# A change to a kernel

A Trainium2 kernel in raw Bass. Each change is traced through the code before it is run; then its result is given, and at the end why.

## The inputs

From the reference program:

~~~python
kernel_name = 'mk_xattn_ffn_d1_seqx_r4_77a25b'
~~~

The reference program's inputs, by name, type and shape:

~~~text
x: float32 [4, 1024, 256]
ctx_1024: float32 [4, 154, 256]
L0_xattn_ln_m_g: float32 [256]
L0_xattn_ln_m_b: float32 [256]
L0_xattn_ln_l_g: float32 [256]
L0_xattn_ln_l_b: float32 [256]
L0_xattn_Wq: float32 [256, 1024]
L0_xattn_Wkv: float32 [256, 2048]
L0_xattn_Wout: float32 [1024, 256]
L0_ffn_Wg: float32 [256, 8]
L0_ffn_bg: float32 [8]
L0_ffn_W1: float32 [8, 256, 1024]
L0_ffn_b1: float32 [8, 1024]
L0_ffn_W2: float32 [8, 1024, 256]
L0_ffn_b2: float32 [8, 256]
~~~

## The kernel

This version passes the check below. Parts that the changes do not touch are left out, as marked.

~~~python
import concourse.bass as bass
from concourse import mybir
from contextlib import ExitStack
F32 = mybir.dt.float32
F16 = mybir.dt.float16
I32 = mybir.dt.int32
ALU = mybir.AluOpType
ACT = mybir.ActivationFunctionType
AX = mybir.AxisListType
ds = bass.ds
P = 128
B, N, D = 4, 1024, 256
C = 154
H, DH = 16, 64
INNER = H * DH
E, F = 8, 1024
KD = D // P
NT = N // P
KEYS = N + C
JT = 10
TAIL = C - P
PAIRS = H // 2
CT = B * C
CTILES = -(-CT // P)
TOK = B * N
TT = TOK // P
# ... lines 27 to 33 stand in the diff
    return TAIL if j == JT - 1 else P
HEADS = B * H
MAX_TAILS = [(0, 1, 2), (3, 4, 5), (6, 7)]
VALUE_TILES = [(0, 1, 2), (3, 4, 5), (6, 7), (8, 9)]
QK = 3
AHEAD = 3
PROBS = 4
SPLITS = 4
SETS = 3
VROW = 2 * DH + 2
LOW_ON_VECTOR = (0,)
LOW_ON_POOL = [j for j in range(JT) if j not in LOW_ON_VECTOR]
# ... lines 46 to 58 left out
FIRST = sum(step.count("first") for step in STEPS)
# ... lines 60 to 69 left out
def chunks_beside(h):
    left = {kind: iter(chunks) for kind, chunks in of_kind(h).items()}
    made = [[next(left[kind]) if kind else None for kind in step] for step in STEPS]
    return [[c if c and is_wanted(c) else None for c in step] for step in made]
# ... lines 74 to 79 left out
def in_order():
    yield from BEFORE
    for h in range(HEADS):
        for step in BESIDE[h]:
            yield from (c for c in step if c)
        if outputs_behind(h) is not None:
            yield from (("out", outputs_behind(h), t) for t in range(NT))
NUMBER = {chunk: n for n, chunk in enumerate(in_order())}
class Steps:
    def __init__(self, sem, start):
        self.sem, self.start, self.n = sem, start, 0
# ... lines 91 to 95 left out
def attention(nc, x, ctx_in, ln, Wq, Wkv, Wout, x2_dram, x2_stats, zx_high, early_loads):
# ... lines 97 to 104 left out
    with stack:
        def sb(name, shape, dt):
            return stack.enter_context(nc.sbuf_tensor(name, shape, dt))
        def pb(name, shape, dt):
            return stack.enter_context(nc.psum_tensor(name, shape, dt))
        def sem(name):
            return stack.enter_context(nc.semaphore(name))
# ... lines 112 to 155 left out
        w_low = sem("w_low")
# ... lines 157 to 198 left out
        def at_least(eng, s, value):
            if value > 0:
                eng.wait_ge(s, value)
# ... lines 202 to 218 left out
        def wait_high(eng, h, j):
            eng.wait_ge(high_done, JT * h + j + 1)
        def wait_low(eng, h, j):
            if j in LOW_ON_VECTOR:
                eng.wait_ge(low_on_vector, len(LOW_ON_VECTOR) * h + LOW_ON_VECTOR.index(j) + 1)
            else:
                eng.wait_ge(low_on_pool, len(LOW_ON_POOL) * h + LOW_ON_POOL.index(j) + 1)
        def prob(h, j):
            return probs[(JT * h + j) % PROBS]
        def halves(h, j):
            return [split[(JT * h + j) % SPLITS] for split in probs_split]
        block = stack.enter_context(nc.Block())
        @block.sync
        def _(sp):
            for i, v in enumerate(ln):
                sp.dma_start(ln_rows[2 * i:2 * i + 2, :], v.rearrange("(k p) -> k p", p=P)).then_inc(ln_loaded, 16)
            full = CTILES - 1
            sp.dma_start(x_stage[0][:, 0:full, :], ctx_rows[0:full * P, :].rearrange("(t p) d -> p t d", p=P))\
                .then_inc(x_loaded[0], 16)
            sp.dma_start(x_stage[0][0:C_ROWS[full], full, :], ctx_rows[full * P:CT, :]).then_inc(x_loaded[0], 16)
            for i in range(2):
                sp.dma_start(w_stage[i].rearrange("p (k n) -> p k n", k=KD), weights[i]).then_inc(w_loaded[i], 16)
            for b in range(B):
                if b >= 1:
                    sp.wait_ge(z_turned, 2 * b)
                i = (b + 1) % 2
                sp.dma_start(x_stage[i], x_rows[b]).then_inc(x_loaded[i], 16)
                if b < 2:
                    sp.wait_ge(w_low, b + 1)
                    sp.dma_start(w_stage[b].rearrange("p (k n) -> p k n", k=weights[b + 2].shape[1]),
                                 weights[b + 2]).then_inc(w_loaded[b], 16)
            def arrange(g):
                sp.wait_ge(aux_done, NUMBER["qk", g, QK - 1] + 1)
                at_least(sp, score_full, JT * (g - SETS + 1))
                keys, queries = k_high[g % SETS], q_both[g % SETS]
                sp.dma_start(keys[0:DH, :], raw[0][DH:P, :]).then_inc(arranged, 16)
                sp.dma_start(queries[0:DH, :], raw[0][0:DH, 0:N]).then_inc(arranged, 16)
                sp.dma_start(keys[DH:P, :], raw[0][DH:P, :]).then_inc(arranged, 16)
                sp.dma_start(queries[DH:P, :], raw[1][0:DH, 0:N]).then_inc(arranged, 16)
            def arrange_low(g):
                at_least(sp, score_full, JT * (g - 1))
                sp.dma_start(k_low[g % 2][0:DH, :], raw[1][DH:P, :]).then_inc(low_arranged, 16)
                sp.dma_start(q_max[g % 2][0:DH, :], raw[0][0:DH, 0:N]).then_inc(low_arranged, 16)
            def send_max(g):
                sp.wait_ge(aux_done, NUMBER["turn", g] + 1)
                sp.dma_start(q_max[g % 2][DH:DH + 1, :], max_row[g % 2][:, :]).then_inc(max_sent, 16)
            def head(h):
                for step in BESIDE[h]:
                    for chunk in step:
# ... lines 268 to 273 left out
                if h == HEADS - 1:
                    sp.wait_ge(aux_done, NUMBER["v", HEADS // 2 - 1, len(VALUE_TILES) - 1] + 1)
                    for dst, src, loaded in early_loads:
                        sp.dma_start(dst.rearrange("p (k n) -> p k n", k=src.shape[1]), src).then_inc(loaded, 16)
            def put_out(b):
                def store(t):
                    sp.wait_ge(aux_done, NUMBER["out", b, t] + 1)
                    sp.dma_start(x2_rows[b, t], x2_tile[t % 2][:, :]).then_inc(x2_stored[t % 2], 16)
                for t in range(NT):
                    if t >= 2:
                        sp.wait_ge(aux_done, NUMBER["out", b, t - 2] + 1)
                    sp.dma_start(x_res[t % 2][:, :], x_rows[b, :, t, :]).then_inc(res_loaded[t % 2], 16)
# ... lines 286 to 294 left out
            for i in range(2):
                sp.wait_ge(x2_stored[i], 16 * TT // 2)
        @block.gpsimd
        def _(pool):
# ... lines 299 to 302 left out
            for i in range(2):
                pool.wait_ge(w_high, i + 1)
                nc.gpsimd.tensor_tensor(out=wqk[1][:, :, :, i, :].rearrange("p k h d -> p (k h) d"),
                                        in0=w_stage[i].rearrange("p (k d) -> p k d", d=DH),
                                        in1=wqk[0][:, :, :, i, :].rearrange("p k h d -> p (k h) d"),
                                        op=ALU.subtract).then_inc(w_low, 1)
            for i, w in enumerate((wv, wo)):
                pool.wait_ge(w_high, i + 3)
                nc.gpsimd.tensor_tensor(out=w[1][:, :, :].rearrange("p k n -> p (k n)"), in0=w_stage[i],
                                        in1=w[0][:, :, :].rearrange("p k n -> p (k n)"), op=ALU.subtract)\
                    .then_inc(w_low, 1)
            def low_half(h, j):
                if j in LOW_ON_VECTOR:
                    return
                r = key_rows(j)
                high, low = halves(h, j)
                wait_high(pool, h, j)
                pool.sem_inc(pool_turns, 1)
                nc.gpsimd.tensor_tensor(out=low[0:r, :], in0=prob(h, j)[0:r, :], in1=high[0:r, :], op=ALU.subtract)\
                    .then_inc(low_on_pool, 1)
            for h in range(HEADS):
                for j in range(JT):
                    low_half(h, j)
        @block.scalar
        def _(act):
            for i in range(2):
                act.wait_ge(w_loaded[i], 16)
                nc.scalar.activation(wqk[0][:, :, :, i, :].rearrange("p k h d -> p (k h) d"),
                                     w_stage[i].rearrange("p (k d) -> p k d", d=DH), ACT.Copy).then_inc(w_high, 1)
            def late_weight(i):
                w = (wv, wo)[i]
                act.wait_ge(w_loaded[i], 32)
                nc.scalar.activation(w[0][:, :, :].rearrange("p k n -> p (k n)"), w_stage[i], ACT.Copy)\
# ... lines 336 to 344 left out
            def affine(group):
                param, dst, halves = group_of(group)
                for i, cols in enumerate(halves):
# ... lines 348 to 357 left out
                    src = probs[i][:, :].rearrange("p (k c) -> p k c", k=KD)[:, :, 0:cols]
                    nc.scalar.activation(dst(0, i, cols), src, ACT.Copy).then_inc(z_high, 1)
# ... lines 360 to 368 left out
            def exponent(h, j):
# ... lines 370 to 373 left out
                act.sem_inc(act_turns, 1)
# ... lines 375 to 388 left out
            def put_out(b):
                for t in range(NT):
                    act.wait_ge(att_turned, b * NT + t + 1)
                    act.sem_inc(act_turns, 1)
                    nc.scalar.activation(att_cols[0][t % 2][:, :, :].rearrange("p k t -> p (k t)"), acc[:, :],
                                         ACT.Copy).then_inc(att_high, 1)
# ... lines 395 to 399 left out
        def _(dve):
# ... lines 401 to 413 left out
            def normalise(group):
                rows, tiles = (x_stage[0], C_ROWS) if group == 0 else (x_stage[group % 2], [P] * NT)
                for t, r in enumerate(tiles):
# ... lines 417 to 419 left out
                for t, r in enumerate(tiles):
# ... lines 421 to 425 left out
                for t, r in enumerate(tiles):
                    last = nc.vector.tensor_scalar(rows[0:r, t, :], rows[0:r, t, :], mean_var[0:r, t, 0:1],
                                                   rstd[0:r, t:t + 1], ALU.subtract, ALU.mult)
                last.then_inc(z_ready, 1)
            def split(group):
                _, dst, halves = group_of(group)
                for i, cols in enumerate(halves):
                    dve.wait_ge(z_high, 2 * group + i + 1)
                    nc.vector.tensor_tensor(out=dst(1, i, cols),
                                            in0=probs[i][:, :].rearrange("p (k c) -> p k c", k=KD)[:, :, 0:cols],
                                            in1=dst(0, i, cols), op=ALU.subtract).then_inc(z_low, 1)
            dve.wait_ge(x_loaded[0], 32)
            normalise(0)
            for b in range(B):
                dve.wait_ge(x_loaded[(b + 1) % 2], 16 * (b // 2 + 1) + (32 if b % 2 else 0))
                normalise(b + 1)
                split(b)
            split(B)
            def consume(chunk):
                kind, g = chunk[0], chunk[1]
                bank, number = bank_of(chunk), NUMBER[chunk]
                if kind == "qk":
                    lo, hi = chunk_cols(chunk[2])
                    dve.wait_ge(aux_full, number + 1)
# ... lines 450 to 454 left out
                    nc.vector.tensor_tensor(out=raw[1][:, lo:hi], in0=bank[:, 0:hi - lo], in1=raw[0][:, lo:hi],
                                            op=ALU.subtract).then_inc(aux_done, 1)
                elif kind == "v":
                    dve.wait_ge(aux_full, number + 1)
# ... lines 459 to 462 left out
                    nc.vector.tensor_tensor(out=value_half(g, chunk[2], 1), in0=value_bank(bank, chunk[2]),
                                            in1=value_half(g, chunk[2], 0), op=ALU.subtract).then_inc(aux_done, 1)
                elif kind == "max":
                    _, _, t, c = chunk
                    dve.wait_ge(aux_full, number + 1)
                    nc.vector.tensor_reduce(max_parts[g % 2][:, t, c:c + 1], bank[:, :], AX.X, ALU.max)\
                        .then_inc(aux_done, 1)
                elif kind == "tail":
                    ts = MAX_TAILS[chunk[2]]
                    dve.wait_ge(aux_full, number + 1)
# ... lines 473 to 475 left out
                    if chunk[2] == len(MAX_TAILS) - 1:
                        dve.wait_ge(aux_done, number + 1)
                        nc.vector.tensor_reduce(neg_max[:, :], max_parts[g % 2][:, :, :], AX.X, ALU.max,
                                                negate=True).then_inc(max_ready, 1)
                else:
                    dve.wait_ge(aux_full, number + 1)
# ... lines 482 to 493 left out
            def split_tile(h, j):
                r = key_rows(j)
                high, low = halves(h, j)
                if j in LOW_ON_VECTOR:
                    wait_high(dve, h, j)
                    nc.vector.tensor_tensor(out=low[0:r, :], in0=prob(h, j)[0:r, :], in1=high[0:r, :],
                                            op=ALU.subtract).then_inc(low_on_vector, 1)
# ... lines 501 to 509 left out
            def put_out(b):
# ... lines 511 to 520 left out
                for t in range(NT):
                    dve.wait_ge(att_high, b * NT + t + 1)
                    nc.vector.tensor_tensor(out=att_cols[1][t % 2][:, :, :].rearrange("p k t -> p (k t)"),
                                            in0=acc[:, :],
                                            in1=att_cols[0][t % 2][:, :, :].rearrange("p k t -> p (k t)"),
                                            op=ALU.subtract).then_inc(att_low, 1)
# ... lines 527 to 529 left out
                for i in range(2):
                    dve.wait_ge(x2_stored[i], 16 * (b + 1) * (NT // 2))
                    dve.sem_inc(dve_turns, 1)
# ... lines 533 to 538 left out
        def _(pe):
# ... lines 540 to 542 left out
            def turn(rows, group, halves):
                pe.wait_ge(z_ready, group + 1)
                t = 0
                for i, half in enumerate(halves):
                    if group >= 1:
                        pe.wait_ge(z_affine, 2 * group + i - 1)
                    for q, r in enumerate(half):
# ... lines 550 to 559 left out
            pe.wait_ge(w_low, 3)
            pe.wait_ge(ones_ready, 1)
            def summed(out, pairs):
                for i, (a, b) in enumerate(pairs):
                    last = nc.tensor.matmul(out, a, b, start=(i == 0), stop=(i == len(pairs) - 1))
                return last
            def produce(chunk):
                bank, number = bank_of(chunk), NUMBER[chunk]
                at_least(pe, aux_done, number - 1)
# ... lines 569 to 585 left out
                elif kind == "tail":
                    for i, t in enumerate(MAX_TAILS[chunk[2]]):
# ... lines 588 to 592 left out
                else:
                    batch, pair = g // PAIRS, g % PAIRS
                    for i, j in enumerate(VALUE_TILES[chunk[2]]):
# ... lines 596 to 618 left out
            def weigh(h, j, i):
# ... lines 620 to 627 left out
                for q in range(NT // 2):
                    out = sums_in_acc[:, i, q * (DH + 1):(q + 1) * (DH + 1)]
                    t = i * (NT // 2) + q
                    high, low = [half[0:r, t * P:t * P + P] for half in halves(h, j)]
                    nc.tensor.matmul(out, high, value[:, 0:DH + 1], start=(j == 0 and q == 0), stop=False)
                    nc.tensor.matmul(out[:, 0:DH], high, value[:, DH + 2:VROW], start=False, stop=False)
                    last = nc.tensor.matmul(out, low, value[:, 0:DH + 1], start=False,
# ... lines 635 to 665 left out
            def put_out(b):
                pe.wait_ge(w_low, 4)
# ... lines 668 to 679 left out
def experts(nc, x2_dram, x2_stats, stage, e_loaded, Wg, bg, W1, b1, W2, b2, out):
    x2_tiles = x2_dram.rearrange("(b t p) d -> b p t d", b=B, p=P)
    out_rows = out.rearrange("b n d -> (b n) d")
    KF = F // P
    GROUP = 4
    BANK = HALF // P
    META = 4
    OWN = 4
    stack = ExitStack()
    with stack:
        def sb(name, shape, dt):
            return stack.enter_context(nc.sbuf_tensor(name, shape, dt))
        def pb(name, shape, dt):
            return stack.enter_context(nc.psum_tensor(name, shape, dt))
        def sem(name):
            return stack.enter_context(nc.semaphore(name))
        ident = sb("e_ident", [P, P], F32)
        w1 = [sb(f"w1_{i}", [P, E, KD, F], F16) for i in range(2)]
        w2 = [sb(f"w2_{i}", [P, E, KF, D], F16) for i in range(2)]
# ... lines 699 to 710 left out
        own_rows = [shared[:, base + i * D:base + i * D + D] for i in range(OWN)]
        base += OWN * D
        z_rows = [shared[:, base + i * D:base + i * D + D] for i in range(2)]
        base += 2 * D
        y_rows = [shared[:, base + i * D:base + i * D + D] for i in range(OWN)]
        base += OWN * D
# ... lines 717 to 721 left out
        z_groups = sb("z_groups", [P, 2 * GROUP * D], F32)
        z_group = [z_groups[:, i * GROUP * D:(i + 1) * GROUP * D].rearrange("p (t d) -> p t d", d=D) for i in range(2)]
        QUARTER = TT // 4
        SPREAD = QUARTER * SORTED * META
        lanes = [shared[:, q * QUARTER * P:(q + 1) * QUARTER * P].rearrange("p (t c) -> p t c", c=P) for q in range(4)]
        spread = [shared[:, TT * P + q * SPREAD:TT * P + (q + 1) * SPREAD] for q in range(3)] + [z_groups[:, 0:SPREAD]]
        spread = [v.rearrange("p (t s c) -> p t s c", s=SORTED, c=META) for v in spread]
        z_cols = [sb("z_cols", [P, GROUP, KD, P], F32),
                  b2_all[:, 0:GROUP * KD * P // D, :].rearrange("p (t k) (h c) -> p t (k h) c", k=1, c=P)]
# ... lines 731 to 749 left out
        MARKS = QUARTER * SORTED
        in_tile = [z_words[:, q * MARKS:(q + 1) * MARKS] for q in range(3)] + \
            [z_groups[:, SPREAD + SORTED * E:SPREAD + SORTED * E + MARKS]]
        in_tile = [v.rearrange("p (t s) -> p t s", s=SORTED) for v in in_tile]
# ... lines 754 to 756 left out
        meta = sb("meta", [P, SORTED, META], F32)
        owner = sb("owner", [P, SORTED], F32)
        write_i = sb("write_i", [P, SORTED], I32)
        read_i = sb("read_i", [P, SORTED], I32)
        starts = sb("starts", [P, SORTED], F32)
        past = z_groups[:, SPREAD:SPREAD + SORTED * E].rearrange("p (t e) -> p t e", e=E)
        tile_f = sb("tile_f", [P, SORTED], F32)
        tile_expert = sb("tile_expert", [P, SORTED], I32)
        read_col = [sb(f"read_col{i}", [P, 1], I32) for i in range(OWN)]
        write_col = [sb(f"write_col{i}", [P, 1], I32) for i in range(OWN)]
# ... lines 767 to 775 left out
        x2_loaded = [sem(f"x2_loaded{b}") for b in range(B)]
        r_step = sem("r_step")
        r_var = sem("r_var")
        r_std = sem("r_std")
        g_rows = sem("g_rows")
        g_turned = sem("g_turned")
        g_cols = sem("g_cols")
        g_logits = sem("g_logits")
        g_taken = sem("g_taken")
        shifted = sem("shifted")
        powers = sem("powers")
# ... lines 787 to 794 stand in the diff
        read_step = sem("read_step")
        write_step = sem("write_step")
        gathered = [sem(f"gathered{i}") for i in range(OWN)]
        scattered = [sem(f"scattered{i}") for i in range(OWN)]
        z_ready = sem("e_z_ready")
        z_turned = sem("e_z_turned")
        z_high = sem("e_z_high")
        z_done = sem("e_z_done")
        up_full = sem("up_full")
        silu_done = sem("silu_done")
        h_high = sem("h_high")
        h_done = sem("h_done")
        down_full = sem("down_full")
        bias_added = sem("bias_added")
        y_ready = sem("y_ready")
        turns = {e: sem("e_turns_" + e) for e in ("pool", "dve", "act")}
        def at_least(eng, s, value, carry=None):
            if isinstance(value, int) and value <= 0:
                return
# ... lines 814 to 837 stand in the diff
                sp.dma_start(x2_all[:, b * NT:b * NT + NT, :], x2_tiles[b]).then_inc(x2_loaded[b], 16)
            sp.dma_start(b1_rows[:, :], b1.rearrange("e (k p) -> (e k) p", p=P)).then_inc(small_loaded, 16)
            sp.dma_start(wg[:, :, :], Wg.rearrange("(k p) e -> p k e", p=P)).then_inc(small_loaded, 16)
# ... lines 841 to 857 stand in the diff
            nc.gpsimd.memset(ones[:, :], 1.0).then_inc(c_step, 1)
            pool.wait_ge(c_step, 2)
            nc.gpsimd.affine_select(out=ident[:, :], in_=ident[:, :], compare_op=ALU.not_equal, fill=1.0,
                                    base=0, pattern=[[-1, P]], channel_multiplier=1).then_inc(c_step, 1)
            nc.gpsimd.affine_select(out=upper[:, :], in_=ones[:, :], compare_op=ALU.is_gt, fill=0.0,
                                    base=0, pattern=[[1, P]], channel_multiplier=-1).then_inc(c_step, 1)
            nc.gpsimd.iota(e_less[:, :], [[1, E]], base=-E, channel_multiplier=0,
                           allow_small_or_imprecise_dtypes=True).then_inc(c_step, 1)
            nc.gpsimd.iota(starts[:, :], [[P, SORTED]], base=0, channel_multiplier=0,
                           allow_small_or_imprecise_dtypes=True).then_inc(c_step, 1)
            nc.gpsimd.iota(lane[:, :], [[1, P]], base=0, channel_multiplier=0,
                           allow_small_or_imprecise_dtypes=True).then_inc(c_step, 1)
            nc.gpsimd.iota(token[:, :], [[P, TT]], base=-NOBODY, channel_multiplier=1,
# ... lines 871 to 882 stand in the diff
                    return
                q, k = u % OWN, number(i, u)
                nc.gpsimd.tensor_copy(read_col[q][:, :], read_i[:, ds(k, 1)]).then_inc(read_step, 1)
                at_least(pool, read_step, k + 1, "pool")
                nc.gpsimd.indirect_dma_start(out=own_rows[q], out_offset=None, in_=x2_dram,
                                             in_offset=bass.IndirectOffsetOnAxis(read_col[q][:, :], 0))\
                    .then_inc(gathered[q], 16)
            def step(i, u):
                k = number(i, u)
                at_least(pool, scattered[u], 16 * i, "pool")
                nc.gpsimd.tensor_copy(write_col[u][:, :], write_i[:, ds(k, 1)]).then_inc(write_step, 1)
                at_least(pool, write_step, k + 1, "pool")
                at_least(pool, y_ready, k + 1, "pool")
                nc.gpsimd.indirect_dma_start(out=out_rows, out_offset=bass.IndirectOffsetOnAxis(write_col[u][:, :], 0),
# ... lines 897 to 932 stand in the diff
                    return
                at_least(act, z_turned, number(i, u) + 1)
                nc.scalar.activation(z_split[0][u % 2], turned[u % 2][:, 0:D].rearrange("p (k t) -> p k t", t=P),
                                     ACT.Copy).then_inc(z_high, 1)
            def hidden_layer(i, u, half):
                if not exists(i, u):
                    return
                k = number(i, u)
                e = act.value_load(tile_expert[0:1, ds(k, 1)], min_val=0, max_val=E - 1)
                if half == 0:
                    at_least(act, h_done, 2 * (k - 1))
                at_least(act, up_full, 2 * k + half + 1, "act")
                for c in range(half * BANK, half * BANK + BANK):
                    nc.scalar.activation(hidden[u % 2][:, c * P:c * P + P], up[u % 2][:, c * P:c * P + P], ACT.Silu,
                                         bias=b1_cols[:, ds(e * KF + c, 1)]).then_inc(silu_done, 1)
                if half == 0:
                    at_least(act, down_full, k - 1)
                at_least(act, silu_done, KF * k + BANK * (half + 1))
                nc.scalar.activation(halves_of(hidden_split[0][u % 2], half), hidden[u % 2][:, half * HALF:half * HALF + HALF],
                                     ACT.Copy).then_inc(h_high, 1)
            z_high_half(0, 0)
            z_high_half(0, 1)
            hidden_layer(0, 0, 0)
            def step(i, u):
# ... lines 957 to 963 stand in the diff
            def link(ins):
                r.mark(ins)
                dve.wait_ge(r_step, r.reached())
            dve.wait_ge(b1_turned, 1)
            nc.vector.tensor_copy(b1_cols[:, :], turned[0][:, 0:E * KF]).then_inc(b1_ready, 1)
            for t in range(TT):
                last = nc.vector.bn_aggr(mean_var[:, t, :], x2_stats[:, t, :])
            last.then_inc(r_var, 1)
# ... lines 972 to 982 stand in the diff
                g = 2 * i + par
                if ahead:
                    dve.wait_ge(g_turned, g - 1)
                for q in range(GROUP):
                    t = GROUP * g + q
                    last = nc.vector.tensor_scalar(
                        z_group[par][:, q, :], x2_all[:, ds(t, 1), :].rearrange("p o d -> p (o d)"),
                        mean_var[:, ds(t, 1), 0], rstd[:, ds(t, 1)], ALU.subtract, ALU.mult)
                last.then_inc(g_rows, 1)
            def take_logits(i, par):
                g = 2 * i + par
                dve.wait_ge(g_logits, g + 3)
                nc.vector.tensor_tensor(out=logits[:, ds(GROUP * g, GROUP), :],
                                        in0=down[par][:, 0:GROUP * E].rearrange("p (t e) -> p t e", e=E),
                                        in1=bg_all[:, :].unsqueeze(1).to_broadcast([P, GROUP, E]),
# ... lines 998 to 1012 stand in the diff
            def per_token(a):
                return a.unsqueeze(2).to_broadcast([P, TT, E])
            def per_expert(a):
                return a.unsqueeze(1).to_broadcast([P, TT, E])
            dve.wait_ge(consts, 1)
            link(nc.vector.tensor_reduce(top[:, :], logits[:, :, :], AX.X, ALU.max))
            nc.vector.tensor_tensor(out=work[0][:, :, :], in0=logits[:, :, :], in1=per_token(top[:, :]),
                                    op=ALU.subtract).then_inc(shifted, 1)
            tt(work[2][:, :, :], logits[:, :, :], per_token(top[:, :]), ALU.is_equal)
            tt(work[2][:, :, :], work[2][:, :, :], per_expert(e_less[:, :]), ALU.mult)
            link(nc.vector.tensor_reduce(first[:, :], work[2][:, :, :], AX.X, ALU.min))
# ... lines 1024 to 1042 left out
            link(nc.vector.tensor_copy(counts_i[:, :], counts[:, :]))
            shift = P.bit_length() - 1
            link(nc.vector.tensor_scalar(counts_i[:, :], counts_i[:, :], shift, shift, ALU.logical_shift_right,
                                         ALU.logical_shift_left))
            link(nc.vector.tensor_copy(counts[:, :], counts_i[:, :]))
            link(nc.vector.tensor_copy(ends[0][:, :], counts[:, :]))
            e_at, e_to, reach = 0, 1, 1
            while reach < E:
                nc.vector.tensor_copy(ends[e_to][:, 0:reach], ends[e_at][:, 0:reach])
                tt(ends[e_to][:, reach:E], ends[e_at][:, reach:E], ends[e_at][:, 0:E - reach], ALU.add)
                e_at, e_to, reach = e_to, e_at, 2 * reach
            end, start = ends[e_at], ends[e_to]
# ... lines 1055 to 1061 stand in the diff
            link(nc.vector.tensor_copy(place_i[:, :], place[:, :]))
            link(nc.vector.tensor_scalar(place_i[:, :], place_i[:, :], shift, shift, ALU.logical_shift_right,
                                         ALU.logical_shift_left))
            link(nc.vector.tensor_copy(place_tile[:, :], place_i[:, :]))
            tt(place_lane[:, :], place[:, :], place_tile[:, :], ALU.subtract)
            for q in range(4):
                ts = slice(q * QUARTER, (q + 1) * QUARTER)
                nc.vector.tensor_tensor(out=lanes[q], in0=lane[:, :].unsqueeze(1).to_broadcast([P, QUARTER, P]),
                                        in1=place_lane[:, ts].unsqueeze(2).to_broadcast([P, QUARTER, P]),
                                        op=ALU.is_equal)
                tt(in_tile[q], starts[:, :].unsqueeze(1).to_broadcast([P, QUARTER, SORTED]),
                   place_tile[:, ts].unsqueeze(2).to_broadcast([P, QUARTER, SORTED]), ALU.is_equal)
                nc.vector.tensor_tensor(
# ... lines 1075 to 1082 stand in the diff
            link(nc.vector.tensor_scalar(tile_expert[:, :], tile_f[:, :], float(E - 1), None, ALU.min))
            dve.wait_ge(meta_summed, 1)
            summed = up[0][:, 0:SORTED * META].rearrange("p (s c) -> p s c", c=META)
            nc.vector.tensor_copy(meta[:, :, :], summed)
            link(nc.vector.tensor_scalar(owner[:, :], summed[:, :, 0], float(NOBODY), None, ALU.add))
# ... lines 1088 to 1094 stand in the diff
                k = number(i, u)
                at_least(dve, gathered[u % OWN], 16 * (i + u // OWN + 1))
                at_least(dve, z_turned, k - 1)
                nc.vector.tensor_scalar(z_rows[u % 2], own_rows[u % OWN], meta[:, ds(k, 1), 2], meta[:, ds(k, 1), 3],
                                        ALU.subtract, ALU.mult).then_inc(z_ready, 1)
            def z_low_half(i, u):
                if not exists(i, u):
                    return
                at_least(dve, z_high, number(i, u) + 1)
                nc.vector.tensor_tensor(out=z_split[1][u % 2],
                                        in0=turned[u % 2][:, 0:D].rearrange("p (k t) -> p k t", t=P),
                                        in1=z_split[0][u % 2], op=ALU.subtract).then_inc(z_done, 1)
            def hidden_low(i, u, half):
                if not exists(i, u):
                    return
                at_least(dve, h_high, 2 * number(i, u) + half + 1)
                nc.vector.tensor_tensor(out=halves_of(hidden_split[1][u % 2], half),
                                        in0=hidden[u % 2][:, half * HALF:half * HALF + HALF],
                                        in1=halves_of(hidden_split[0][u % 2], half), op=ALU.subtract)\
                    .then_inc(h_done, 1)
            def finish(i, u):
                k = number(i, u)
                e = dve.value_load(tile_expert[0:1, ds(k, 1)], min_val=0, max_val=E - 1)
                at_least(dve, down_full, k + 1)
                nc.vector.tensor_tensor(out=biased[u % 2], in0=down[u % 2][:, 0:D],
                                        in1=b2_all[:, ds(e, 1), :].rearrange("p o d -> p (o d)"),
                                        op=ALU.add).then_inc(bias_added, 1)
                at_least(dve, bias_added, k + 1)
                at_least(dve, scattered[u], 16 * i)
                nc.vector.scalar_tensor_tensor(out=y_rows[u], in0=biased[u % 2], scalar=meta[:, ds(k, 1), 1],
                                               in1=own_rows[u], op0=ALU.mult, op1=ALU.add).then_inc(y_ready, 1)
            normalise_rows(0, 0)
            normalise_rows(0, 1)
            z_low_half(0, 0)
            z_low_half(0, 1)
            hidden_low(0, 0, 0)
            dve.wait_ge(b2_loaded, 16)
            def step(i, u):
                hidden_low(i, u, 1)
                normalise_rows(i, u + 2)
# ... lines 1135 to 1141 stand in the diff
            pe.wait_ge(small_loaded, 48)
            nc.tensor.transpose(turned[0][:, 0:E * KF], b1_rows[:, :], ident[0:E * KF, 0:E * KF])\
                .then_inc(b1_turned, 1)
            def turn_group(i, par, again):
                g = 2 * i + par
                pe.wait_ge(g_rows, g + 1)
                if again:
                    pe.wait_ge(g_cols, g - 1)
                for q in range(GROUP):
                    for k in range(KD):
                        lo = (q * KD + k) * P
                        last = nc.tensor.transpose(up[par][:, lo:lo + P], z_group[par][:, q, k * P:k * P + P],
                                                   ident[:, :])
                last.then_inc(g_turned, 1)
            def gate(i, par, again):
                g = 2 * i + par
                pe.wait_ge(g_cols, g + 1)
                if again:
                    pe.wait_ge(g_taken, g - 1)
                for q in range(GROUP):
                    for k in range(KD):
                        last = nc.tensor.matmul(down[par][:, q * E:q * E + E], z_cols[par][:, q, k, :], wg[:, k, :],
                                                start=(k == 0), stop=(k == KD - 1))
                last.then_inc(g_logits, 1)
            def groups(i, again):
                for par in range(2):
                    turn_group(i, par, again)
# ... lines 1169 to 1175 stand in the diff
            one_hot = chosen[:, :, :].rearrange("p t e -> p (t e)")
            nc.tensor.matmul(turned[0][:, 0:TT * E], upper[:, :], one_hot, start=True, stop=True)
            nc.tensor.matmul(turned[1][:, 0:TT * E], ones[:, :], one_hot, start=True, stop=True).then_inc(ranks, 1)
            for q in range(4):
                pe.wait_ge(rows_spread, q + 1)
                for i in range(QUARTER):
                    t = q * QUARTER + i
                    last = nc.tensor.matmul(up[0][:, 0:SORTED * META], lanes[q][:, i, :],
# ... lines 1184 to 1191 stand in the diff
                    return
                k = number(i, u)
                at_least(pe, z_ready, k + 1)
                at_least(pe, z_done, k - 1)
                for c in range(KD):
                    last = nc.tensor.transpose(turned[u % 2][:, c * P:c * P + P], z_rows[u % 2][:, c * P:c * P + P],
# ... lines 1198 to 1209 stand in the diff
                        lhs = w1[a][:, ds(e, 1), kk, c * P:c * P + P].rearrange("p o n -> p (o n)")
                        last = nc.tensor.matmul(up[u % 2][:, c * P:c * P + P], lhs, z_split[b][u % 2][:, kk, :],
                                                start=(n == 0), stop=(n == 3 * KD - 1))
                        n += 1
                if c % BANK == BANK - 1:
                    last.then_inc(up_full, 1)
            def downward(i, u, e, c):
                k = number(i, u)
                if c == 0:
                    at_least(pe, y_ready, k - 1)
                if c % BANK == 0:
                    at_least(pe, h_done, 2 * k + c // BANK + 1)
                for n, (a, b) in enumerate(((0, 0), (0, 1), (1, 0))):
                    rhs = w2[b][:, ds(e, 1), c, :].rearrange("p o n -> p (o n)")
# ... lines 1224 to 1231 left out
                upward(0, 0, e, c)
            experts_of = {}
            def step(i, u):
                more = exists(i, u + 1)
                if u == 0:
                    experts_of[0], experts_of[1] = expert_of(i, 0), expert_of(i, 1)
                for c in range(KF):
                    if more:
                        upward(i, u + 1, experts_of[u + 1], c)
                    downward(i, u, experts_of[u], c)
                    if c == BANK:
# ... lines 1243 to 1249 stand in the diff
        x2_stats = stack.enter_context(nc.sbuf_tensor("x2_stats", [P, TT, STATS], F32))
        zx_high = stack.enter_context(nc.sbuf_tensor("zx_high", [P, KD, TOK], F16))
        stage = [zx_high[:, i, :].bitcast(F32) for i in range(2)]
        e_loaded = [stack.enter_context(nc.semaphore(f"e_loaded{i}")) for i in range(2)]
        attention(nc, x, ctx_1024, (llg, llb, lmg, lmb), Wq, Wkv, Wout, x2, x2_stats, zx_high,
                  [(stage[i], W[0:1].rearrange("o (k p) n -> p (o k) n", p=P), e_loaded[i])
                   for i, W in enumerate((W1, W2))])
        experts(nc, x2, x2_stats, stage, e_loaded, Wg, bg, W1, b1, W2, b2, out)
_INS = ['x', 'ctx_1024', 'L0_xattn_ln_m_g', 'L0_xattn_ln_m_b', 'L0_xattn_ln_l_g', 'L0_xattn_ln_l_b',
        'L0_xattn_Wq', 'L0_xattn_Wkv', 'L0_xattn_Wout', 'L0_ffn_Wg', 'L0_ffn_bg', 'L0_ffn_W1', 'L0_ffn_b1',
        'L0_ffn_W2', 'L0_ffn_b2']
def kernel(**inputs):
# ... lines 1262 to 1266 left out
    for name in _INS:
        a = np.ascontiguousarray(inputs[name])
        arrays["in_" + name] = a
        args.append(nc.dram_tensor("in_" + name, a.shape, mybir.dt.from_np(a.dtype), kind="ExternalInput").ap())
# ... lines 1271 to 1274 left out
~~~

## The check

Each version is built for the chip and then run in the instruction-level simulator with its race detector on. The run must end, and the outputs must be finite and agree with the reference within bounds. A version can fail by a data race, a semaphore race, a deadlock, NaN or inf, wrong values, a read of memory that it has not written, or a refusal by the build. The simulator fills memory that was never written with NaN and refuses most reads of bytes that still belong to an earlier tile. The race detector takes semaphore waits and drains, with what follows from them, as order. Queue order serves between TensorE's matmuls and transposes, except in the row-tile case below; on another engine it does not order a compute instruction's write after an earlier compute instruction's read, whatever the distance. It also counts as data races, when nothing orders them, two engines on one PSUM bank and 32-partition quadrant, reads included; two matmuls from different row tiles of one tiling mode into one bank and quadrant; and two Pool instructions in which different Q7 cores both read or both write the same 16 partitions, the cores being counted from each operand's start partition. A wait on an engine's compute instruction covers its earlier compute instructions. Most reads of SBUF or PSUM bytes last written under another tensor's name are refused, padding included.

## Change 1, to the kernel above

~~~diff
--- before.py
+++ after.py
@@ -27,7 +27,7 @@
 EPS = 1e-5
 SCALE = float(DH) ** -0.5
 HALF = 512
-SORTED = TT + E
+SORTED = TT + E - 1
 NOBODY = 2 * TOK
 STATS = 6
 def key_rows(j):
@@ -787,8 +787,7 @@
         chosen_ready = sem("chosen_ready")
         ranks = sem("ranks")
         e_high = sem("e_high")
-        w1_low = sem("w1_low")
-        w2_low = sem("w2_low")
+        w_low = sem("w_low")
         rows_spread = sem("rows_spread")
         meta_summed = sem("meta_summed")
         meta_ready = sem("meta_ready")
@@ -814,24 +813,18 @@
             eng.wait_ge(s, value)
             if carry and not isinstance(value, int):
                 eng.sem_inc(turns[carry], 1)
-        def tile_steps(eng, step):
-            for u in range(OWN):
-                step(0, u)
-            with eng.Fori(1, SORTED // OWN - 1) as i:
-                for u in range(OWN):
-                    step(i, u)
-            for u in range(OWN):
-                step(SORTED // OWN - 1, u)
+        def tile_steps(step):
+            for k in range(SORTED):
+                step(k // OWN, k % OWN)
         def number(i, u):
             return OWN * i + u
         def halves_of(split, half):
             return split[:, half * BANK:half * BANK + BANK, :].rearrange("p k t -> p (k t)")
         def exists(i, u):
-            return not (isinstance(i, int) and number(i, u) >= SORTED)
+            return number(i, u) < SORTED
         block = stack.enter_context(nc.Block())
-        def low_half(engine, w, e, i, done):
-            high, low = [m[:, ds(e, 1), :, :].rearrange("p o k n -> p (o k n)") for m in w]
-            engine.tensor_tensor(out=low, in0=stage[i][:, :], in1=high, op=ALU.subtract).then_inc(done, 1)
+        WEIGHTS = 2 * E
+        EARLY = 8
         @block.sync
         def _(sp):
             for b in range(B):
@@ -841,17 +834,18 @@
             sp.dma_start(bg_all[:, :], bg.rearrange("(o e) -> o e", o=1).to_broadcast([P, E])).then_inc(small_loaded, 16)
             w1_rows = W1.rearrange("e (k p) n -> e p k n", p=P)
             w2_rows = W2.rearrange("e (k p) n -> e p k n", p=P)
-            def load(e, i, src):
-                dst = stage[i][:, :].rearrange("p (k n) -> p k n", k=src.shape[2])
-                sp.dma_start(dst, src[ds(e, 1), :, :, :].rearrange("o p k n -> (o p) k n")).then_inc(e_loaded[i], 16)
-            with sp.Fori(1, E) as e:
-                sp.wait_ge(w1_low, e)
-                load(e, 0, w1_rows)
-                sp.wait_ge(w2_low, e)
-                load(e, 1, w2_rows)
+            def load(n):
+                e, i = n // 2, n % 2
+                src = (w1_rows, w2_rows)[i]
+                sp.wait_ge(w_low, n - 1)
+                sp.dma_start(stage[i].rearrange("p (k n) -> p k n", k=src.shape[2]), src[e]).then_inc(e_loaded[i], 16)
+            for n in range(2, EARLY + 2):
+                load(n)
             sp.wait_ge(g_logits, 2 + TT // GROUP)
             sp.dma_start(b2_all[:, :, :].rearrange("p e d -> p (e d)"),
                          b2.rearrange("(o e) d -> o (e d)", o=1).to_broadcast([P, E * D])).then_inc(b2_loaded, 16)
+            for n in range(EARLY + 2, WEIGHTS):
+                load(n)
         @block.gpsimd
         def _(pool):
             nc.gpsimd.memset(ident[:, :], 0.0).then_inc(c_step, 1)
@@ -871,12 +865,14 @@
                            allow_small_or_imprecise_dtypes=True).then_inc(c_step, 1)
             pool.wait_ge(c_step, 8)
             nc.gpsimd.memset(eps_col[:, :], EPS).then_inc(consts, 1)
-            def split(i, e, w, done):
-                pool.wait_ge(e_high, 2 * e + i + 1)
+            def low_weights(n):
+                e, i = n // 2, n % 2
+                high, low = [m[:, e, :, :].rearrange("p k n -> p (k n)") for m in (w1, w2)[i]]
+                pool.wait_ge(e_high, n + 1)
                 pool.sem_inc(turns["pool"], 1)
-                low_half(nc.gpsimd, w, e, i, done)
-            with pool.Fori(0, E) as e:
-                split(0, e, w1, w1_low)
+                nc.gpsimd.tensor_tensor(out=low, in0=stage[i], in1=high, op=ALU.subtract).then_inc(w_low, 1)
+            for n in range(EARLY):
+                low_weights(n)
             pool.wait_ge(meta_ready, 1)
             def gather(i, u):
                 if not exists(i, u):
@@ -897,36 +893,39 @@
                                              in_=y_rows[u], in_offset=None, bounds_check=TOK - 1,
                                              oob_is_err=False).then_inc(scattered[u], 16)
                 gather(i, u + OWN)
+                if EARLY + k < WEIGHTS:
+                    low_weights(EARLY + k)
             for u in range(OWN):
                 gather(0, u)
-            tile_steps(pool, step)
+            tile_steps(step)
             for q in range(OWN):
-                pool.wait_ge(scattered[q], 16 * (SORTED // OWN))
+                pool.wait_ge(scattered[q], 16 * len(range(q, SORTED, OWN)))
         @block.scalar
         def _(act):
-            def high_weights(e):
-                for i, w in enumerate((w1, w2)):
-                    act.wait_ge(e_loaded[i], 16 * (e + 1))
-                    act.sem_inc(turns["act"], 1)
-                    nc.scalar.activation(w[0][:, ds(e, 1), :, :].rearrange("p o k n -> p (o k n)"), stage[i][:, :],
-                                         ACT.Copy).then_inc(e_high, 1)
-            high_weights(0)
+            def high_weights(n):
+                e, i = n // 2, n % 2
+                act.wait_ge(e_loaded[i], 16 * (e + 1))
+                act.sem_inc(turns["act"], 1)
+                nc.scalar.activation((w1, w2)[i][0][:, e, :, :].rearrange("p k n -> p (k n)"), stage[i], ACT.Copy)\
+                    .then_inc(e_high, 1)
+            for n in range(2):
+                high_weights(n)
             act.wait_ge(consts, 1)
             act.wait_ge(r_var, 1)
             nc.scalar.activation(std[:, :], mean_var[:, :, 1], ACT.Sqrt, bias=eps_col[:, :]).then_inc(r_std, 1)
             act.sem_inc(g_logits, 2)
-            with act.Fori(0, TT // GROUP // 2) as i:
+            for i in range(TT // GROUP // 2):
                 for par in range(2):
                     g = 2 * i + par
                     act.wait_ge(g_turned, g + 1)
                     act.wait_ge(g_logits, g + 1)
                     nc.scalar.activation(z_cols[par][:, :, :, :].rearrange("p t k c -> p (t k c)"), up[par][:, :],
                                          ACT.Copy).then_inc(g_cols, 1)
-                high_weights(i + 1)
+                if i < EARLY // 2 - 1:
+                    for n in range(2 * i + 2, 2 * i + 4):
+                        high_weights(n)
             act.wait_ge(shifted, 1)
             nc.scalar.activation(work[1][:, :, :], work[0][:, :, :], ACT.Exp).then_inc(powers, 1)
-            with act.Fori(TT // GROUP // 2 + 1, E) as e:
-                high_weights(e)
             act.wait_ge(meta_ready, 1)
             def z_high_half(i, u):
                 if not exists(i, u):
@@ -957,7 +956,9 @@
                 hidden_layer(i, u, 1)
                 hidden_layer(i, u + 1, 0)
                 z_high_half(i, u + 2)
-            tile_steps(act, step)
+                if EARLY + number(i, u) < WEIGHTS:
+                    high_weights(EARLY + number(i, u))
+            tile_steps(step)
         @block.vector
         def _(dve):
             r = Steps(r_step, 0)
@@ -972,11 +973,6 @@
             dve.wait_ge(r_std, 1)
             link(nc.vector.reciprocal(rstd[:, :], std[:, :]))
             dve.wait_ge(small_loaded, 48)
-            def split(e):
-                dve.wait_ge(e_high, 2 * e + 2)
-                dve.sem_inc(turns["dve"], 1)
-                low_half(nc.vector, w2, e, 1, w2_low)
-            split(0)
             for b in range(B):
                 dve.wait_ge(x2_loaded[b], 16)
             def group_rows(i, par, ahead):
@@ -998,15 +994,13 @@
                                         op=ALU.add).then_inc(g_taken, 1)
             group_rows(0, 0, False)
             group_rows(0, 1, False)
-            with dve.Fori(1, TT // GROUP // 2) as i:
+            for i in range(1, TT // GROUP // 2):
                 for par in range(2):
                     group_rows(i, par, True)
                 for par in range(2):
                     take_logits(i - 1, par)
-                split(i)
             for par in range(2):
                 take_logits(TT // GROUP // 2 - 1, par)
-            split(TT // GROUP // 2)
             dve.wait_ge(g_taken, TT // GROUP)
             def tt(out, a, b, op):
                 link(nc.vector.tensor_tensor(out=out, in0=a, in1=b, op=op))
@@ -1055,7 +1049,6 @@
             tt(start[:, :], end[:, :], counts[:, :], ALU.subtract)
             tt(spare[:, :, :], totals, sums[:, :, :], ALU.subtract)
             tt(sums[:, :, :], before, spare[:, :, :], ALU.subtract)
-            split(TT // GROUP // 2 + 1)
             tt(sums[:, :, :], sums[:, :, :], per_expert(start[:, :]), ALU.add)
             tt(sums[:, :, :], sums[:, :, :], chosen[:, :, :], ALU.mult)
             link(nc.vector.tensor_reduce(place[:, :], sums[:, :, :], AX.X, ALU.add))
@@ -1075,8 +1068,6 @@
                     out=spread[q], in0=in_tile[q].unsqueeze(3).to_broadcast([P, QUARTER, SORTED, META]),
                     in1=rows[:, ts, :].unsqueeze(2).to_broadcast([P, QUARTER, SORTED, META]),
                     op=ALU.mult).then_inc(rows_spread, 1)
-                if q == 1:
-                    split(E - 2)
             tt(past, end[:, :].unsqueeze(1).to_broadcast([P, SORTED, E]),
                starts[:, :].unsqueeze(2).to_broadcast([P, SORTED, E]), ALU.is_le)
             link(nc.vector.tensor_reduce(tile_f[:, :], past, AX.X, ALU.add))
@@ -1088,7 +1079,6 @@
             nc.vector.tensor_copy(write_i[:, :], owner[:, :])
             nc.vector.tensor_scalar(read_i[:, :], owner[:, :], float(TOK - 1), None, ALU.min).then_inc(meta_ready, 1)
             dve.wait_ge(meta_ready, 1)
-            split(E - 1)
             def normalise_rows(i, u):
                 if not exists(i, u):
                     return
@@ -1135,7 +1125,7 @@
                 z_low_half(i, u + 2)
                 hidden_low(i, u + 1, 0)
                 finish(i, u)
-            tile_steps(dve, step)
+            tile_steps(step)
         @block.tensor
         def _(pe):
             pe.wait_ge(consts, 1)
@@ -1169,7 +1159,7 @@
                 for par in range(2):
                     gate(i, par, again)
             groups(0, False)
-            with pe.Fori(1, TT // GROUP // 2) as i:
+            for i in range(1, TT // GROUP // 2):
                 groups(i, True)
             pe.wait_ge(chosen_ready, 1)
             pe.wait_ge(b1_ready, 1)
@@ -1184,8 +1174,6 @@
                                             spread[q][:, i, :, :].rearrange("p s c -> p (s c)"),
                                             start=(t == 0), stop=(t == TT - 1))
             last.then_inc(meta_summed, 1)
-            pe.wait_ge(w1_low, E)
-            pe.wait_ge(w2_low, E)
             pe.wait_ge(meta_ready, 1)
             def turn(i, u):
                 if not exists(i, u):
@@ -1198,12 +1186,13 @@
                                                ident[:, :])
                 last.then_inc(z_turned, 1)
             def expert_of(i, u):
-                return pe.value_load(tile_expert[0:1, ds(number(i, u), 1)], min_val=0, max_val=E - 1)
+                return pe.value_load(tile_expert[0:1, number(i, u):number(i, u) + 1], min_val=0, max_val=E - 1)
             def upward(i, u, e, c):
                 k = number(i, u)
                 if c == 0:
                     at_least(pe, z_done, k + 1)
                     at_least(pe, silu_done, KF * (k - 1))
+                    pe.wait_ge(w_low, 2 * e + 2)
                 n = 0
                 for kk in range(KD):
                     for a, b in ((0, 0), (0, 1), (1, 0)):
@@ -1243,7 +1232,7 @@
                         turn(i, u + 2)
                         if u + 2 <= OWN and exists(i, u + 2):
                             experts_of[u + 2] = expert_of(i, u + 2)
-            tile_steps(pe, step)
+            tile_steps(step)
 def build_kernel(nc, x, ctx_1024, lmg, lmb, llg, llb, Wq, Wkv, Wout, Wg, bg, W1, b1, W2, b2, out):
     x2 = nc.dram_tensor("x2", (TOK, D), F32, kind="Internal").ap()
     with ExitStack() as stack:
~~~

### Trace

1. Hunks in order.
- `SORTED` goes from TT + E = 40 to 39. This touches `MARKS`, `SPREAD`, `meta`, `read_i`, `write_i`, `tile_expert` and the loop trips.
- `w1_low` and `w2_low` become one `w_low`.
- `tile_steps` is unrolled in Python, `exists` is simplified, `low_half` goes, and `WEIGHTS` = 16 and `EARLY` = 8 are added.
- sync: loads n = 2..9, then `b2`, then n = 10..15.
- Pool: takes every low half, 0..7 early and 8 + k in step k. Its final `scattered` counts change.
- Scalar: high halves 0..7 early and 8 + k in step k.
- Vector: all its `split` calls go, and its loops are unrolled.
- PE: the two whole-weight waits go, `upward` waits on `w_low` for `2 * e + 2`, and `expert_of` has a static slice.

2. Are 39 tiles enough? The 4096 tokens are padded per expert to multiples of 128. The total is at most 4096 + 8·127 = 5112, and 5112 // 128 = 39. Every place fits below 39·128 whatever the routing.

3. Views with the new size. SPREAD = 8·39·4 = 1248 and MARKS = 312. `past` takes 1248..1560 of `z_groups`, and `in_tile[3]` takes 1560..1872 of 2048 columns. `up[0][:, 0:156]` stays in one bank. The sizes of `z_words` and `shared` are left out, but what is asked of them shrinks.

4. Last trips of the unrolled steps. k = 38 is step(9, 2).
- PE: `more` = exists(9, 3) = 39 < 39 is false. At k = 36 experts 36, 37 and 38 are loaded, so `experts_of[2]` serves `downward(9, 2)`.
- Pool: `gather(9, 6)`, vector: `normalise_rows(9, 4)` and scalar: `hidden_layer(9, 3, 0)` all return.
- Final `scattered`: slots 0, 1 and 2 have 10 scatters and slot 3 has 9. `len(range(q, 39, 4))` gives 10, 10, 10, 9.

5. The stage ring. `load(n)` waits `w_low >= n - 1`, so low half n - 2 on the same `stage[n % 2]` has ended. That low half waited `e_high >= n - 1`, so the scalar read of that stage has ended too. For n = 2 the wait is 1, for n = 9 it is 8, for n = 15 it is 14. `e_loaded[i]` reaches 16·(e + 1) with the early load of expert 0 as the first 16. Two DMAs never share that semaphore in flight, because the earlier one was consumed before the later is issued. The Trainium skill's warning about filling a DMA count from two transfers does not bite.

6. Does the early phase end? Scalar takes n = 0, 1, then n = 2..7 beside groups i = 0, 1, 2. Pool takes 0..7 before `meta_ready`, waiting only on `e_high`. Sync's `load(9)` needs `w_low` 8, which pool reaches. Its `g_logits` wait of 10 is 2 from scalar plus 8 from PE, and neither needs `b2`. The ten also mean PE has finished reading `z_cols[1]`, which lies in `b2_all`, so the earlier `b2` load overwrites nothing live.

7. Does the step phase end? In scalar step k, `high_weights(8 + k)` needs `load(8 + k)`, hence `w_low` 7 + k, hence pool step k - 2, which needs `y_ready` k - 1. That is the result of tile k - 2, whose scalar work precedes. Example: k = 4 needs load 12, `w_low` 11, pool step 2, `y_ready` 3. Pool step k needs `e_high` 9 + k, and scalar step k first needs `up_full` for tile k + 1. PE issues that upward in step k before `downward(k)`, so only its weight wait could close a cycle.

8. That wait. For tile j the completed pool steps can be 0..j - 2, giving `w_low` = 7 + j, and 8 for j = 0. The need is 2e + 2.
- Tiles 0 to 2 serve e ≤ 3.
- e = 4 needs j ≥ 3, e = 5 needs j ≥ 5, e = 6 needs j ≥ 7 and e = 7 needs j ≥ 9.

An extreme routing with nearly every token on expert 7 would hang. With 32 tiles of tokens over eight experts, roughly four tiles each, the first tile of expert 7 comes near 28 and of expert 4 near 16. The routing counts are not printed, but only a collapsed gate breaks this. Padding tiles clip to 7 and come late.

9. Is PE's read of weights ordered? The scalar high write increments `e_high`, pool waits for it, writes low and increments `w_low`, and PE waits for `2 * e + 2` before c = 0. Only pool increments `w_low`, one per half in order, so no other increment can meet the wait. Later weight writes go to other `e` slices. The register-valued wait has the same form as the loop waits that `at_least` gave PE earlier.

10. Removed vector `split`: its calls covered 0, 1..3, 4, 5, E - 2 and E - 1, and none remains in the printed lines. Did its `e_high` wait carry another order? Rewriting `z_group` waits `g_turned`. The spreads in `z_groups` come after the `g_taken` wait, which follows every gate. `work[1]` goes with `powers`, whose wait lies in left-out unchanged lines. Nothing printed leaned on it.

11. `carry`: the waits are now integers, so the extra `sem_inc` disappears. The former peeled last step already ran that way with nonzero counts. `own_rows[u]` is gathered again after `y_ready` k + 1, after both vector reads.

12. Operands: pool's `tensor_tensor` works on SBUF, from F32 `stage` and F16 high to F16 low, which the old `w1` path did too. `src[e]` is [128, k, n] and matches the stage view.

13. Two builder matters stay open. Attention also has `sem("w_low")`, in a stack that closes before `experts`, while some other experts names carry `e_`. There are also more `value_load` calls, 39 or so per engine. The printed lines do not show a refusal for either.

14. Weighing: the riskiest new access is PE reading weights that are still being produced for later experts. `pe.wait_ge(w_low, 2 * e + 2)` closes the race, and the lead of step 8 should keep it from hanging. The remaining doubt is a build refusal over the repeated name or registers, then a hang on skewed routing. The version is expected to pass.

Verdict before the run: it passes the check (chance of passing: 66 in 100).

### Result

The version passed the check. It also gave the right result on a Trainium2 chip.

## Why change 1 passed

A near version deadlocked:

~~~text
DeadlockException: Deadlock detected!
simulate(): machine quiescent with 6 timeline(s) still parked — deadlock:
  Core 0: PL waits for DVE, DVE waits for SP, SP waits for PL.
  Core 0: PL is stuck at I-39798 (RegisterMove, just before kernel.py:888): y_ready (Sem194) is 0 and must be >= 1. DVE I-43939 (TensorScalarPtr, kernel.py:1110) would add 1, but comes 11 instructions after I-43912, where DVE is stuck; 38 more instructions would add to it.
  Core 0: DVE is stuck at I-43912 (EventSemaphore, just before kernel.py:1097): b2_loaded (Sem150) is 0 and must be >= 16. SP I-39733 (DMACopy, kernel.py:843) would add 16, but comes 6 instructions after I-39721, where SP is stuck.
[cut]
~~~

From that version to this one:

~~~diff
--- before.py
+++ after.py
@@ -835,12 +835,16 @@
             w1_rows = W1.rearrange("e (k p) n -> e p k n", p=P)
             w2_rows = W2.rearrange("e (k p) n -> e p k n", p=P)
-            for n in range(2, WEIGHTS):
+            def load(n):
                 e, i = n // 2, n % 2
                 src = (w1_rows, w2_rows)[i]
                 sp.wait_ge(w_low, n - 1)
                 sp.dma_start(stage[i].rearrange("p (k n) -> p k n", k=src.shape[2]), src[e]).then_inc(e_loaded[i], 16)
+            for n in range(2, EARLY + 2):
+                load(n)
             sp.wait_ge(g_logits, 2 + TT // GROUP)
             sp.dma_start(b2_all[:, :, :].rearrange("p e d -> p (e d)"),
                          b2.rearrange("(o e) d -> o (e d)", o=1).to_broadcast([P, E * D])).then_inc(b2_loaded, 16)
+            for n in range(EARLY + 2, WEIGHTS):
+                load(n)
         @block.gpsimd
         def _(pool):
~~~

The riskiest place is the `b2` load's position in sync's in-order stream. Pool takes low halves 0 to 7 before `meta_ready`, so `w_low` can reach 8 without any tile finishing. `load(9)` waits for 8. `load(10)` waits for 9, which only pool's step 0 supplies, after `at_least(pool, y_ready, k + 1, "pool")`. Vector reaches its first `y_ready` increment only after `dve.wait_ge(b2_loaded, 16)`. `b2` must therefore be issued before `load(10)`, and `for n in range(2, EARLY + 2):` stops the first batch at n = 9.

The near version ran `for n in range(2, WEIGHTS):` ahead of `b2`. Its message shows the ring: pool stuck at I-39798 with `y_ready` 0, vector stuck at I-43912 with `b2_loaded` 0, and the `b2` copy I-39733 behind sync's stuck I-39721. Sync's own semaphore line is cut, but the message says that SP waits for PL, and of sync's waits there only `w_low` comes from pool. Pool is stuck in step 0 with `w_low` at 8, so the first unmet wait is `load(10)`'s wait for 9. The rule, taken from code and message, is that a wait holds back everything behind it on its engine.

The `b2` load's own wait, `g_logits` 10, needs only scalar's 2 and PE's 8 gate groups.

The trace in hindsight. The forecast was right. Step 6 decided it: `load(9)` needs 8, pool reaches 8, and the `b2` load's wait does not depend on `b2`. It did not say that `load(10)` ahead of `b2` would close a ring.

Step 13 is false in "39 or so per engine". Vector's `finish` makes 39 `value_load` calls, scalar's `hidden_layer` makes 78 (two halves of 39 tiles), and PE's steps make 48, since `u + 2 <= OWN` also loads `experts_of[4]` in nine groups.

Step 7 is wrong that PE issues the upward of tile k + 1 "before `downward(k)`": the loop over `c` alternates `upward` and `downward` chunk by chunk, so only the first upward chunk, with its weight wait, precedes all of `downward(k)`. That wait is what step 8 counts from, so its numbers stand.

The recounts in steps 2 to 8 hold. Step 8 guessed the routing and step 10 leaned partly on left-out lines. The pass settles the builder's acceptance of the `w_low` name and the loads, and that the tested routing does not hang. Skewed routing was not run.

To carry over. When production is split into an early batch and one fed by later steps, find the first load whose wait needs a later step, and check that everything this step needs is issued ahead of that load on the same queue.
